# A change to a kernel

A Trainium2 kernel in raw Bass. Each change is traced through the code before it is run; then its result is given, and at the end why.

## The inputs

From the reference program:

~~~python
kernel_name = 'mk_vit_tower_postln_d1_tok_img1024_r4_b4d672'
~~~

The reference program's inputs, by name, type and shape:

~~~text
x: float32 [128, 3, 84, 84]
L0_tok_pixel_masks: float32 [4, 1, 168, 168]
L0_tok_conv_w: float32 [256, 3, 14, 14]
L0_tok_class_emb: float32 [256]
L0_tok_la_ln_q_g: float32 [256]
L0_tok_la_ln_q_b: float32 [256]
L0_tok_la_wq: float32 [256, 256]
L0_tok_la_ln_kv_g: float32 [256]
L0_tok_la_ln_kv_b: float32 [256]
L0_tok_la_wkv: float32 [256, 512]
L0_tok_la_proj_w: float32 [256, 256]
L0_tok_la_proj_b: float32 [256]
L0_tok_ga_ln_q_g: float32 [256]
L0_tok_ga_ln_q_b: float32 [256]
L0_tok_ga_wq: float32 [256, 256]
L0_tok_ga_ln_kv_g: float32 [256]
L0_tok_ga_ln_kv_b: float32 [256]
L0_tok_ga_wkv: float32 [256, 512]
L0_tok_ga_proj_w: float32 [256, 256]
L0_tok_ga_proj_b: float32 [256]
L0_tok_mod_w: float32 [256, 256]
L0_tok_mod_b: float32 [256]
L0_attn_Wq: float32 [256, 256]
L0_attn_bq: float32 [256]
L0_attn_Wk: float32 [256, 256]
L0_attn_bk: float32 [256]
L0_attn_Wv: float32 [256, 256]
L0_attn_bv: float32 [256]
L0_attn_rel_emb: float32 [16, 1023]
L0_ffn_W1: float32 [8, 256, 1024]
L0_ffn_b1: float32 [8, 1024]
L0_ffn_W2: float32 [8, 1024, 256]
L0_ffn_b2: float32 [8, 256]
L0_ffn_Wg: float32 [256, 8]
L0_ffn_bg: float32 [8]
~~~

## The kernel

This version passes the check below. Parts that the changes do not touch are left out, as marked.

~~~python
from contextlib import ExitStack
import concourse.bass as bass
from concourse import mybir
ALU = mybir.AluOpType
ACT = mybir.ActivationFunctionType
F32 = mybir.dt.float32
F32R = mybir.dt.float32r
U32 = mybir.dt.uint32
AX_X = mybir.AxisListType.X
EPS = 1e-5
def build(nc, x, conv_w, class_emb, q_g, q_b, wq, kv_g, kv_b, wkv, proj_w, proj_b, gq_g, gq_b, gwq,
          gkv_g, gkv_b, gwkv, gproj_w, gproj_b, mod_w, mod_b, aWq, abq, aWk, abk, aWv, abv, rel,
          W1, b1, W2, b2, Wg, bg, out):
    B, CIN, IMG, _ = x.shape
    C = conv_w.shape[0]
    PS = conv_w.shape[2]
    P = 128
    KC = C // P
    GRID = IMG // PS
    CS = 3
    NW = (GRID // CS) ** 2
    NP = CS * CS
    NT = NW * NP
    H8 = 8
    DH = C // H8
    T = NW + 1
    H16 = rel.shape[0]
    DK = C // H16
    E, _, HID = W1.shape
    J = HID // P
    assert B == P and C == 256 and GRID == 2 * CS and NW == 4 and E == 8
    LINES = CIN * PS
    CL = P // PS
    K = CL * PS
    NK = -(-LINES // CL)
    START = [min(k * CL, LINES - CL) for k in range(NK)]
    OVER = ((NK - 1) * CL - START[-1]) * PS
    CW = C + 2
    GROUPS = [(0, 3), (3, NK)]
    TOK = T * P
# ... lines 41 to 51 stand in the diff
    BANKS = -(-T // 2)
    with ExitStack() as ctx:
        def sb(name, shape, dt=F32):
            return ctx.enter_context(nc.sbuf_tensor(name, shape, dt))
        def sem(name):
            return ctx.enter_context(nc.semaphore(name))
        psum = ctx.enter_context(nc.psum_tensor("psum", [P, 8, 512], F32))
        PATCH_BANK = (0, 1, 2)
        CONV_BANK = (3, 4)
# ... lines 61 to 66 stand in the diff
        GATE_BANK = 7
        BIAS_BANK = 6
        ident = sb("ident", [P, P])
        minus_half = sb("minus_half", [P, 16])
        iota8i = sb("iota8i", [P, E], mybir.dt.int32)
        iota8 = sb("iota8", [P, E])
        wg_sb = sb("wg_sb", [P, KC, E])
        zeros = sb("zeros", [P, C])
        all_ones = sb("all_ones", [P, P])
        before = sb("before", [P, P])
        spare_i = sb("spare_i", [P, T], mybir.dt.int32)
        spare = sb("spare", [P, T])
        blocks_i = sb("blocks_i", [1, MAX_BLOCKS], mybir.dt.int32)
        block_no = sb("block_no", [1, MAX_BLOCKS])
        qkv_w = sb("qkv_w", [P, KC, 3 * C])
        rows_in = sb("rows_in", [E * J + 2 * KC, P])
        cols = sb("cols", [P, E * J + 2 * KC])
# ... lines 84 to 97 left out
        bn = sb("bn", [P, T, 6])
        mv = sb("mv", [P, T, 2])
        ve = sb("ve", [P, T])
        rs = sb("rs", [P, T])
# ... lines 102 to 104 left out
        hs = sb("hs", [P, T, C])
# ... lines 106 to 150 left out
        kvb_wide = sbs("kvb_wide", [P, KC, P])
        gwq_sb = sbs("gwq_sb", [P, KC, C])
        row["gq_g"] = sbs("row_gq_g", [P, C])
        row["gq_b"] = sbs("row_gq_b", [P, C])
        class_ln = sbs("class_ln", [P, C])
        start_memory.close()
        prod = sbt("prod", [P, NP, C])
        gkv_sb = sbt("gkv_sb", [P, NW, H8 + C])
        local = sbt("local", [P, 2, C])
        tokenizer_memory.close()
        w1_raw = sb("w1_raw", [P, KC, HID])
        w2_raw = sb("w2_raw", [P, J, C])
        w1_hi, w1_lo, w2_hi, w2_lo = [], [], [], []
        for u in range(2):
            for parts, name, shape in ((w1_hi, "w1_hi", [P, KC, HID]), (w1_lo, "w1_lo", [P, KC, HID]),
                                       (w2_hi, "w2_hi", [P, J, C]), (w2_lo, "w2_lo", [P, J, C])):
                parts.append(sb(f"{name}{u}", shape, F32R))
# ... lines 168 to 174 stand in the diff
        xt_lo = sb("xt_lo", [P, KC, TOK], F32R)
        g8 = sb("g8", [P, 6, T, E])
        gt = sb("gt", [P, 10, T])
        top_at = sb("top_at", [P, T, E], U32)
        gates = sb("gates", [P, T, E])
        gates_t = sb("gates_t", [T * E, P])
        b2_wide = sb("b2_wide", [T * E, T, C])
        choice = sb("choice", [P, 2, T, E])
        chosen = sb("chosen", [P, T + 1, E])
        later = sb("later", [P, E, E])
        need = sb("need", [P, 6, E])
        place = sb("place", [P, T, E])
        placed = sb("placed", [P, 2, T, E])
        found = sb("found", [P, 4, 2, T])
        row_to = sb("row_to", [P, 2, T], U32)
        row_from = sb("row_from", [P, 2, T], U32)
        passed = sb("passed", [1, MAX_BLOCKS, E])
# ... lines 192 to 201 left out
        fin = h1
# ... lines 203 to 235 left out
        result_copied = sem("result_copied")
        var_done = sem("var_done")
        rstd_done = sem("rstd_done")
        last_rstd_done = sem("last_rstd_done")
        redln_done = sem("redln_done")
        redp_done = sem("redp_done")
        pool_scored = sem("pool_scored")
        pool_weighed = sem("pool_weighed")
        shifted = sem("shifted")
        exp_done = sem("exp_done")
        probs_done = sem("probs_done")
        agg_done = sem("agg_done")
        local_done = sem("local_done")
        kvln_done = sem("kvln_done")
        class_ln_done = sem("class_ln_done")
        class_keys_done = sem("class_keys_done")
        gagg_done = sem("gagg_done")
        token_done = sem("token_done")
# ... lines 254 to 260 stand in the diff
        xt_copied = sem("xt_copied")
        xt_turned = sem("xt_turned")
        xt_split = sem("xt_split")
        gate_scored = sem("gate_scored")
        gates_done = sem("gates_done")
        gates_turned = sem("gates_turned")
        gates_t_copied = sem("gates_t_copied")
        zeros_made = sem("zeros_made")
        chosen_made = sem("chosen_made")
        ranked = sem("ranked")
        rows_found = sem("rows_found")
        x_cleared = sem("x_cleared")
        rows_sent = sem("rows_sent")
        x_loaded = [sem(f"x_loaded_{u}") for u in range(2)]
        x_turned = sem("x_turned")
        xb_hi_done = sem("xb_hi_done")
        xb_split = sem("xb_split")
# ... lines 278 to 288 left out
        w_lo_done = sem("w_lo_done")
        hidden_done = sem("hidden_done")
        relu_done = sem("relu_done")
        h_hi_done = sem("h_hi_done")
        h_split = sem("h_split")
        hidden_used = sem("hidden_used")
        acc_ready = sem("acc_ready")
        fin_done = sem("fin_done")
        dve_chain = sem("dve_chain")
        pool_chain = sem("pool_chain")
        RED, QUERY, SCORE, WEIGH, SUM, PROJ = 10, 11, 13, 16, 18, 21
        LOCAL_STEP = (23, 32, 41, 50)
        MOD_STEP = (24, 33, 42, 51)
        GKV_STEP = (25, 34, 43, 52)
        TOKEN_STEP = (26, 35, 44, 53)
        QKV_STEP = (41, 43, 45, 54)
        TAKE_STEP = (44, 46, 47, 56)
# ... lines 306 to 312 stand in the diff
        SPLIT0 = NT + 2
        STEPS = CLASSO + 6
        def extras(s):
            found = [(kind, w) for w in range(NW) for kind, at in
                     (("query", QUERY), ("proj", PROJ)) if s == NP * w + at]
            found += [(kind, w) for kind, steps in (("gkv", GKV_STEP), ("mod", MOD_STEP), ("qkv", QKV_STEP))
                      for w in range(NW) if s == steps[w]]
            if s == CLASSQ:
                found.append(("gquery", 0))
            if s == CLASSO:
                found.append(("gproj", 0))
            if s == CLASSO + 3:
                found.append(("qkv", NW))
            return found
        turn_order = []
        result_order = []
        for s in range(STEPS):
            if 0 <= s - KV_LAG < NT:
                turn_order.append(("kv", s - KV_LAG))
            if 0 <= s - KV_LAG - 1 < NT:
                result_order.append(("kv", s - KV_LAG - 1, 0))
            for kind, w in extras(s - 1):
                result_order.append((kind, w, 0))
                if kind == "qkv":
                    result_order.append((kind, w, 1))
            turn_order += extras(s)
        kv_turns = [sum(k == "kv" for k, _ in turn_order[:i]) for i in range(len(turn_order) + 1)]
        plain_turns = [i - n for i, n in enumerate(kv_turns)]
        def copied(kind, w, part=0):
            return result_order.index((kind, w, part)) + 1
        def slot_of(t):
            w, n = divmod(t, NP)
            return n // CS, ((w % 2) * CS + n % CS) * PS
        VAR_ORDER = [found for s in range(STEPS) for found in
# ... lines 347 to 353 stand in the diff
        x_rows = nc.dram_tensor("x_rows", [SPARE + TOK, C], F32, kind="Internal").ap()
        y_rows = nc.dram_tensor("y_rows", [SPARE, C], F32, kind="Internal").ap()
        LATE = 26
        POOL_PAIRS = 3
        def pairs_step(w):
            return PAIR_STEP[w] if w < NW else CLASSO + 5
        def pair_products(eng, w, own, a, b):
            if own:
                return eng.tensor_tensor(prod[:, 0:w + 1, :], akv[:, T - 1 - w:T, 0:C],
                                         aq[:, w, :].unsqueeze(1).broadcast_to([P, w + 1, C]), ALU.mult)
            return eng.tensor_tensor(prod[:, w + 1 + a:w + 1 + b, :], aq[:, a:b, :],
                                     akv[:, T - 1 - w, 0:C].unsqueeze(1).broadcast_to([P, b - a, C]), ALU.mult)
        def chunk(h, j):
            return h[:, j % 4 // 2, j % 2 * HALF:j % 2 * HALF + BLOCK]
        def weigh_tokens(eng, i):
            return eng.tensor_tensor(att_prod[:, i].rearrange("p j (h d) -> p j h d", h=H16),
                                     akv[:, :, C:2 * C].rearrange("p j (h d) -> p j h d", h=H16),
                                     att_s[:, 1, i].rearrange("p h j -> p j h").unsqueeze(3).broadcast_to(
                                         [P, T, H16, DK]), ALU.mult)
        block = ctx.enter_context(nc.Block())
        @block.sync
        def _(sp):
# ... lines 376 to 397 left out
            for n, src in enumerate((abq, abk, abv)):
# ... lines 399 to 413 left out
            def load_weights(k, e, first=False):
                for n, (raw, rows, loaded) in enumerate(((w1_raw, w1_rows, w1_loaded), (w2_raw, w2_rows, w2_loaded))):
# ... lines 416 to 463 left out
        def _(act):
# ... lines 465 to 470 left out
            def patch_highs(t):
                if t >= 2:
                    act.wait_ge(conv_done, t - 1)
                for g, (a, b) in enumerate(GROUPS):
# ... lines 475 to 478 left out
            def copy_centred(t):
                act.wait_ge(conv_done, t + 1)
                if t >= CEN_RING:
                    act.wait_ge(turned, turn_order.index(("kv", t - CEN_RING)) + 1)
# ... lines 483 to 490 left out
            def copy_turned(item):
                i = turn_order.index(item)
                act.wait_ge(turned, i + 1)
                if item[0] == "kv":
                    if item[1] >= 2:
                        act.wait_ge(projected, result_order.index(("kv", item[1] - 2, 0)) + 1)
# ... lines 497 to 500 left out
            def copy_result(kind, w, part):
                i = result_order.index((kind, w, part))
                act.wait_ge(projected, i + 1)
                src = psum[:, RESULT_BANK[i % 2], :]
                if kind == "kv":
# ... lines 506 to 509 left out
                    nc.scalar.activation(kv[:, v % 2, n, :], src, ACT.Copy).then_inc(result_copied, 1)
                elif kind == "query":
                    nc.scalar.activation(q_sb[:, w % 2, :], src[:, 0:C], ACT.Copy, scale=C ** -0.5
                                         ).then_inc(result_copied, 1)
                elif kind == "gquery":
                    nc.scalar.activation(gq_sb[:], src[:, 0:C], ACT.Copy, scale=C ** -0.5).then_inc(result_copied, 1)
                elif kind == "gkv":
                    nc.scalar.activation(gkv_sb[:, w, :], src[:, 0:H8 + C], ACT.Copy).then_inc(result_copied, 1)
                elif kind == "qkv":
# ... lines 519 to 521 left out
                    nc.scalar.activation(dst, src[:, 0:dst.shape[1]], ACT.Copy).then_inc(result_copied, 1)
                else:
                    nc.scalar.activation(res[:, ("proj", "mod", "gproj").index(kind), :], src[:, 0:C],
                                         ACT.Copy).then_inc(result_copied, 1)
            for s in range(STEPS):
# ... lines 527 to 537 left out
                for kind, w in extras(s - 1):
                    copy_result(kind, w, 0)
                    if kind == "qkv":
                        copy_result(kind, w, 1)
                for item in extras(s):
                    copy_turned(item)
                for w in range(NW):
                    if s == NP * w + SCORE + 2:
                        act.wait_ge(shifted, w + 1)
                        nc.scalar.activation(score[:, 2], score[:, 1], ACT.Exp).then_inc(exp_done, 1)
                if SPLIT0 <= s < SPLIT0 + J:
                    j = s - SPLIT0
                    act.wait_ge(w1_loaded if j < J // 2 else w2_loaded, 16)
                    raw, hi, _ = piece(j)
                    nc.scalar.activation(hi(0), raw, ACT.Copy).then_inc(w_hi_done, 1)
                if s == GATT:
                    act.wait_ge(shifted, NW + 1)
# ... lines 555 to 561 stand in the diff
                nc.scalar.activation(xt_f[:, :, i * P:(i + 1) * P], src, ACT.Copy).then_inc(xt_copied, 1)
            act.wait_ge(shifted, NW + 3)
            nc.scalar.activation(g8[:, 2], g8[:, 1], ACT.Exp).then_inc(exp_done, 1)
            def relu(j):
                act.wait_ge(hidden_done, j + 1)
                if j >= 2:
                    act.wait_ge(h_split, j - 1)
                b = HIDDEN_BANK[j % 2]
                nc.scalar.activation(h_f[:, j % 2, :].rearrange("p (a t) -> p a t", a=2),
                                     psum[:, b:b + 2, 0:HALF], ACT.Relu,
                                     bias=b1_cols[:, DENSE, j:j + 1]).then_inc(relu_done, 1)
            def block_relu(k, e, j):
                act.wait_ge(hidden_done, J * k + j + 1)
                act.wait_ge(h_split, J * k + j - 3)
                nc.scalar.activation(chunk(h_f, j), psum[:, j % 4, 0:BLOCK], ACT.Relu,
                                     bias=b1_cols[:, bass.ds(e, 1), j]).then_inc(relu_done, 1)
            def split_high(k, u, j):
# ... lines 579 to 627 left out
        def _(pe):
            pe.wait_ge(ident_made, 1)
            pe.wait_ge(first_loaded, 16)
            for k in range(NK):
                for h in range(KC):
                    last = nc.tensor.transpose(psum[0:K, k, h * P:(h + 1) * P],
                                               conv_raw[:, h, START[k] * PS:START[k] * PS + K], ident[:])
            last.then_inc(conv_w_turned, 1)
            pe.wait_ge(early_loaded, 16 * 3)
            n = E * J + 2 * KC
            nc.tensor.transpose(psum[:, RESULT_BANK[0], 0:n], rows_in[:], ident[0:n, 0:n]).then_inc(cols_turned, 1)
            def kv_bias_product():
                pe.wait_ge(kvb_widened, 1)
                pe.wait_ge(wkv_loaded, 16)
                for k in range(KC):
                    last = nc.tensor.matmul(psum[:, RESULT_BANK[1], :], kvb_wide[:, k, :], wkv_raw[:, k, :],
                                            start=(k == 0), stop=(k == KC - 1))
                last.then_inc(kv_bias_made, 1)
            def turn_patches(t):
                pe.wait_ge(patches_gathered, t + 1)
                for g, (a, b) in enumerate(GROUPS):
# ... lines 649 to 653 left out
                    for k in range(a, b):
                        last = nc.tensor.transpose(psum[0:K, bank, (k - a) * P:(k - a + 1) * P],
                                                   patches[:, t % 3, START[k] * PS:START[k] * PS + K], ident[:])
                    last.then_inc(patch_turned, 1)
            def convolve(t):
# ... lines 659 to 668 left out
                for m, (p, w) in enumerate(passes):
                    last = nc.tensor.matmul(dst, p, w, start=(m == 0), stop=(m == len(passes) - 1))
                last.then_inc(conv_done, 1)
            def turn(item):
                i = turn_order.index(item)
# ... lines 674 to 699 left out
                else:
                    pe.wait_ge(token_done, w + 1)
                    src = hs[:, w, :]
                for k in range(KC):
                    last = nc.tensor.transpose(psum[:, TURN_BANK, k * P:(k + 1) * P],
                                               src[:, k * P:(k + 1) * P], ident[:])
                last.then_inc(turned, 1)
            def project(kind, w, part):
                i = result_order.index((kind, w, part))
                ti = turn_order.index((kind, w))
                pe.wait_ge(turn_copied, ti + 1)
                if i >= 2:
                    pe.wait_ge(result_copied, i - 1)
# ... lines 713 to 736 left out
                for m, (p, m_w) in enumerate(passes):
                    last = nc.tensor.matmul(psum[:, bank, 0:width], p, m_w, start=(m == 0),
                                            stop=(m == len(passes) - 1))
                last.then_inc(projected, 1)
            def keep_warm(n):
                for _ in range(n):
                    nc.tensor.matmul(psum[:, WARM_BANK, 0:P], ident[:], ident[:], start=True, stop=True)
            for s in range(STEPS):
                if s < NT:
                    turn_patches(s)
                if s == 0:
                    kv_bias_product()
                if s == CLASSQ:
                    pe.wait_ge(late_loaded, 16 * LATE)
                if 0 <= s - KV_LAG < NT:
                    turn(("kv", s - KV_LAG))
                if 0 <= s - 1 < NT:
                    convolve(s - 1)
                if 0 <= s - KV_LAG - 1 < NT:
                    project("kv", s - KV_LAG - 1, 0)
                for kind, w in extras(s - 1):
                    project(kind, w, 0)
                    if kind == "qkv":
                        project(kind, w, 1)
                for item in extras(s):
# ... lines 762 to 780 stand in the diff
                    pe.wait_ge(xt_split, n - 2)
                for k in range(KC):
# ... lines 783 to 795 stand in the diff
                    pe.wait_ge(relu_done, j - 1)
                b = HIDDEN_BANK[j % 2]
                cut = slice(j * P, (j + 1) * P)
                passes = [(w, xt) for k in range(KC) for w, xt in
                          ((w1_hi[0][:, k, cut], xt_hi[:, k, :]), (w1_hi[0][:, k, cut], xt_lo[:, k, :]),
                           (w1_lo[0][:, k, cut], xt_hi[:, k, :]))]
                for m, (w, xt) in enumerate(passes):
                    for a in range(2):
                        last = nc.tensor.matmul(psum[:, b + a, 0:HALF], w, xt[:, a * HALF:(a + 1) * HALF],
                                                start=(m == 0), stop=(m == len(passes) - 1))
                last.then_inc(hidden_done, 1)
            def outer(j):
                pe.wait_ge(h_split, j + 1)
                if j == 0:
                    pe.wait_ge(pool_lo_done, J)
                for i in range(T):
                    dst = psum[:, EXPERT_BANK + i // 2, (i % 2) * C:(i % 2 + 1) * C]
# ... lines 813 to 815 left out
                    for m, (h, w) in enumerate(passes):
                        last = nc.tensor.matmul(dst, h, w, start=(j == 0 and m == 0 and i % 2 == 0),
                                                stop=(j == J - 1 and m == 2), skip_group_check=True)
                last.then_inc(hidden_used, 1)
            def turn_tokens(b, u):
                pe.wait_ge(x_loaded[u], 8 * b + 16 - 8 * u)
                for k in range(KC):
                    for a in range(2):
                        last = nc.tensor.transpose(psum[:, GATE_BANK, k * BLOCK + a * P:k * BLOCK + (a + 1) * P],
                                                   x_block[:, u, a, k * P:(k + 1) * P], ident[:])
                last.then_inc(x_turned, 1)
            def block_hidden(b, u, j):
# ... lines 828 to 836 left out
                for m, (w, xt) in enumerate(passes):
                    last = nc.tensor.matmul(psum[:, j % 4, 0:BLOCK], w, xt, start=(m == 0), stop=(m == len(passes) - 1))
                last.then_inc(hidden_done, 1)
            def block_outer(b, u, j):
# ... lines 841 to 846 left out
                for a in range(2):
                    cut = slice(a * P, (a + 1) * P)
                    for m, (h, w) in enumerate(((h_hi, w2_hi), (h_hi, w2_lo), (h_lo, w2_hi))):
                        last = nc.tensor.matmul(psum[:, EXPERT_BANK + u, a * C:(a + 1) * C], chunk(h, j)[:, cut],
                                                w[w_u][:, j, :], start=(j == 0 and m == 0 and a == 0),
                                                stop=(j == J - 1 and m == 2), skip_group_check=True)
                last.then_inc(hidden_used, 1)
# ... lines 854 to 858 left out
            def rank_tokens():
                pe.wait_ge(chosen_made, 1)
                for n in range(T + 1):
                    last = nc.tensor.matmul(psum[:, GATE_BANK, n * E:(T + 1) * E], before[:] if n == 0 else all_ones[:],
                                            chosen[:, 0:T + 1 - n, :].rearrange("p t e -> p (t e)"),
                                            start=(n == 0), stop=(n == T), skip_group_check=True)
                last.then_inc(ranked, 1)
            pe.wait_ge(pool_lo_done, J // 2)
            hidden(0)
            for j in range(1, J):
# ... lines 869 to 872 left out
                if j == 3:
                    pe.wait_ge(gates_done, 1)
                    pe.wait_ge(rows_found, 1)
                    nc.tensor.transpose(psum[0:T * E, GATE_BANK, 0:P], gates.rearrange("p t e -> p (t e)"), ident[:]
# ... lines 877 to 913 left out
        def _(pool):
            chain = [0]
            def link(ins):
                chain[0] += 1
                ins.then_inc(pool_chain, 1)
                pool.wait_ge(pool_chain, chain[0])
            link(nc.gpsimd.memset(ident[:], 0.0))
            nc.gpsimd.affine_select(out=ident[:], in_=ident[:], compare_op=ALU.not_equal, fill=1.0, base=0,
# ... lines 922 to 935 left out
            def power(dst, src, done):
                nc.gpsimd.tensor_tensor(dst, src, minus_half[:, 0:src.shape[1]], ALU.pow).then_inc(done, 1)
# ... lines 938 to 958 left out
            for k in range(KC):
                last = nc.gpsimd.tensor_copy(kvb_wide[:, k, :], kvb_cols[:, k:k + 1].broadcast_to([P, P]))
            last.then_inc(kvb_widened, 1)
            for s in range(STEPS):
# ... lines 963 to 966 left out
                for w in range(NW):
                    at = s - NP * w
                    if at == RED:
                        pool.wait_ge(var_done, VAR_ORDER.index(("red", w)) + 1)
                        if w < NW - 1:
                            power(rstd[:, w, :], var_eps[:, w, :], rstd_done)
                        else:
                            power(rstd[:, w, NP:], var_eps[:, w, NP:], rstd_done)
                            power(rstd[:, w, 0:NP], var_eps[:, w, 0:NP], last_rstd_done)
# ... lines 976 to 983 left out
                    if at == SCORE:
                        pool.wait_ge(result_copied, copied("query", w))
                        pool.wait_ge(result_copied, copied("kv", NP * w + NP - 1))
# ... lines 987 to 994 left out
                    if at == WEIGH:
                        pool.wait_ge(probs_done, w + 1)
# ... lines 997 to 1001 left out
                    if s == LOCAL_STEP[w]:
                        pool.wait_ge(var_done, VAR_ORDER.index(("local", w)) + 1)
                        power(rs[:, w:w + 1], ve[:, w:w + 1], rstd_done)
                for w in range(1, T):
                    if s == pairs_step(w):
                        pool.wait_ge(qkv_done, w + 1)
                        pool.wait_ge(pairs_scored, w)
                        pool.wait_ge(agg_done, sum(NP * v + SUM + 1 < s for v in range(NW)))
                        if GATT < s:
                            pool.wait_ge(gagg_done, 1)
                        pair_products(nc.gpsimd, w, False, max(0, w - POOL_PAIRS), w).then_inc(pool_paired, 1)
                if s == CLASSQ - 1:
                    pool.wait_ge(var_done, VAR_ORDER.index(("class", 0)) + 1)
                    power(rs[:, NW:T], ve[:, NW:T], rstd_done)
                if SPLIT0 <= s < SPLIT0 + J:
                    j = s - SPLIT0
# ... lines 1018 to 1030 stand in the diff
            for b in range(BANKS):
                cut = slice(2 * b, min(2 * b + 2, T))
                nc.gpsimd.tensor_copy(acc[:, cut, :], h1[:, cut, :]).then_inc(acc_ready, 1)
            def split_low(k, u, j):
                raw, hi, lo = piece(j)
                pool.wait_ge(w_hi_done, J * k + j + 1)
                nc.gpsimd.tensor_tensor(lo(u), raw, hi(u).bitcast(F32), ALU.subtract).then_inc(pool_lo_done, 1)
            for j in (0, 2):
                split_low(1, 1, j)
            pool.wait_ge(rows_found, 1)
            pool.wait_ge(x_cleared, 16)
            for k in range(2):
                for i in range(T):
                    nc.gpsimd.indirect_dma_start(x_rows, bass.IndirectOffsetOnAxis(ap=row_to[:, k, i:i + 1], axis=0),
                                                 h1[:, i, :], None).then_inc(rows_sent, 16)
            for j in (4, 6):
                split_low(1, 1, j)
# ... lines 1048 to 1056 left out
            link(nc.gpsimd.tensor_tensor(ve[:, 0:1], all_ones[:, 0:1], all_ones[:, 0:1], ALU.mult))
            pool.wait_ge(rows_found, 2)
            for i in range(T):
                for k in range(2):
                    nc.gpsimd.indirect_dma_start(att_prod[:, i, k, :], None, y_rows,
                                                 bass.IndirectOffsetOnAxis(ap=row_from[:, k, i:i + 1], axis=0)
                                                 ).then_inc(rows_fetched[i], 16)
            pool.wait_ge(var_done, VAR_ORDER.index("output") + 1)
            power(rs[:, 0:T - 1], ve[:, 0:T - 1], rstd_done)
            pool.wait_ge(var_done, VAR_ORDER.index("output_last") + 1)
            power(rs[:, T - 1:T], ve[:, T - 1:T], rstd_done)
        @block.vector
        def _(dve):
            chain = [0]
            def link(ins):
                chain[0] += 1
                return ins.then_inc(dve_chain, 1)
            def settle():
                dve.wait_ge(dve_chain, chain[0])
# ... lines 1076 to 1087 left out
            link(V.tensor_tensor(conv_lo[0:K, :, C:CW], mean_twice, conv_hi[0:K, :, C:CW].bitcast(F32), ALU.subtract))
            for k in range(NK):
                dve.wait_ge(conv_hi_done, k + 1)
                V.scalar_tensor_tensor(out=conv_lo[0:K, k, 0:C], in0=psum[0:K, k, 0:C],
                                       scalar=conv_mean[0:K, 1, k:k + 1], in1=conv_hi[0:K, k, 0:C].bitcast(F32),
                                       op0=ALU.add, op1=ALU.subtract).then_inc(conv_w_centred, 1)
# ... lines 1094 to 1097 left out
            def split_wkv():
# ... lines 1099 to 1103 left out
                for k in range(KC):
                    last = V.scalar_tensor_tensor(out=wkv_lo[:, k, :], in0=wkv_raw[:, k, :], scalar=kvg_cols[:, k:k + 1],
                                                  in1=wkv_hi[:, k, :].bitcast(F32), op0=ALU.mult, op1=ALU.subtract)
                last.then_inc(wkv_split, 1)
            def patch_lows(t):
                for g, (a, b) in enumerate(GROUPS):
                    dve.wait_ge(patch_hi_done, 2 * t + g + 1)
                    V.tensor_tensor(patch_lo[0:K, t % 2, a:b, :],
                                    psum[0:K, PATCH_BANK[(2 * t + g) % 3], 0:(b - a) * P].rearrange(
                                        "p (k t) -> p k t", t=P),
                                    patch_hi[0:K, t % 2, a:b, :].bitcast(F32), ALU.subtract).then_inc(patch_lo_done, 1)
            def turn_low(t):
                dve.wait_ge(turn_copied, turn_order.index(("kv", t)) + 1)
                V.tensor_tensor(turn_lo[:, t % 2, :], psum[:, TURN_BANK, 0:C], turn_hi[:, t % 2, :].bitcast(F32),
                                ALU.subtract).then_inc(turn_lo_done, 1)
            def layer_norm_stats(src, i):
                link(V.bn_stats(bn[:, i, :], src))
                settle()
                link(V.bn_aggr(mv[:, i, :], bn[:, i, :]))
                settle()
                V.tensor_scalar(ve[:, i:i + 1], mv[:, i, 1:2], EPS, None, ALU.add).then_inc(var_done, 1)
            def layer_norm(dst, src, i, gain, bias, done):
                link(V.tensor_scalar(work[:], src, mv[:, i, 0:1], rs[:, i:i + 1], ALU.subtract, ALU.mult))
# ... lines 1127 to 1130 left out
            def reduced_query(w):
                dve.wait_ge(rstd_done, VAR_ORDER.index(("red", w)) + 1)
# ... lines 1133 to 1148 left out
            def softmax_shift(w):
# ... lines 1150 to 1159 left out
                V.tensor_tensor(score[:, 1], score[:, 0], stat8[:, 0, :].unsqueeze(1).broadcast_to([P, NP, H8]),
                                ALU.subtract).then_inc(shifted, 1)
            def softmax_weights(w):
# ... lines 1163 to 1170 left out
                V.tensor_tensor(probe[:, 1], probe[:, 0], rstd[:, w, 0:NP].unsqueeze(2).broadcast_to([P, NP, H8]),
                                ALU.mult).then_inc(probs_done, 1)
            def weigh_values(w, c):
                n = slice(3 * c, 3 * c + 3)
                dve.wait_ge(probs_done, w + 1)
# ... lines 1176 to 1195 left out
            def take_qkv(w):
                dve.wait_ge(result_copied, copied("qkv", w, 1))
# ... lines 1198 to 1218 left out
            for s in range(STEPS):
# ... lines 1220 to 1225 left out
                if s == CLASSQ - 1:
                    dve.wait_ge(late_loaded, 16 * LATE)
                    layer_norm_stats(row["class"][:], NW)
                if s == CLASSQ + 4:
                    dve.wait_ge(result_copied, copied("gquery", 0))
                    for k in range(KC):
# ... lines 1232 to 1234 left out
                        last = V.tensor_reduce(gwv_sb[:, k, 0:H8], work[:].rearrange("p (h d) -> p h d", h=H8), AX_X, ALU.add)
                        if k < KC - 1:
                            link(last)
                    last.then_inc(class_keys_done, 1)
                    dve.wait_ge(class_keys_done, 1)
                if s == CLASSQ:
                    dve.wait_ge(rstd_done, VAR_ORDER.index(("class", 0)) + 1)
                    layer_norm(class_ln[:], row["class"][:], NW, row["gq_g"][:], row["gq_b"][:], class_ln_done)
                for w in range(NW):
                    at = s - NP * w
                    if at == RED:
# ... lines 1246 to 1249 left out
                        link(V.tensor_scalar(var_eps[:, w, 0:NP], sumsq[:, w, 0:NP], 1.0 / C, EPS, ALU.mult, ALU.add))
                        settle()
                        V.tensor_scalar(var_eps[:, w, NP:NP + 1], sumsq[:, w, NP:NP + 1], 1.0 / (C * NP * NP), EPS,
                                        ALU.mult, ALU.add).then_inc(var_done, 1)
                    if at == RED + 1:
                        reduced_query(w)
                    if at == SCORE:
                        dve.wait_ge(result_copied, copied("query", w))
# ... lines 1258 to 1277 left out
                    if s == LOCAL_STEP[w]:
                        dve.wait_ge(result_copied, copied("proj", w))
# ... lines 1280 to 1282 left out
                        layer_norm_stats(local[:, w % 2, :], w)
                    if s == LOCAL_STEP[w] + 1:
                        dve.wait_ge(rstd_done, VAR_ORDER.index(("local", w)) + 1)
                        layer_norm(kvln[:], local[:, w % 2, :], w, row["gkv_g"][:], row["gkv_b"][:], kvln_done)
                    if s == TOKEN_STEP[w]:
                        dve.wait_ge(result_copied, copied("mod", w))
                        V.tensor_tensor(hs[:, w, :], res[:, 1, :], row["mod_b"][:], ALU.add).then_inc(token_done, 1)
                    if s == TAKE_STEP[w]:
                        take_qkv(w)
                if s == GATT:
                    dve.wait_ge(result_copied, copied("gkv", NW - 1))
# ... lines 1294 to 1297 left out
                    V.tensor_tensor(gscore[:, 1], scores, gstat[:, 0, :].unsqueeze(1).broadcast_to([P, NW, H8]),
                                    ALU.subtract).then_inc(shifted, 1)
# ... lines 1300 to 1304 left out
                    V.tensor_tensor(gprob[:], gscore[:, 2], gstat[:, 2, :].unsqueeze(1).broadcast_to([P, NW, H8]),
                                    ALU.mult).then_inc(probs_done, 1)
                    dve.wait_ge(probs_done, NW + 1)
# ... lines 1308 to 1313 left out
                if s == CLASSO + 2:
                    dve.wait_ge(result_copied, copied("gproj", 0))
                    link(V.tensor_tensor(work[:], res[:, 2, :], row["gproj_b"][:], ALU.add))
                    settle()
                    V.tensor_tensor(hs[:, NW, :], work[:], row["class"][:], ALU.add).then_inc(token_done, 1)
# ... lines 1319 to 1322 left out
                        score_pairs(w)
            settle()
            dve.wait_ge(pairs_scored, T)
            over_keys = [P, T, H16, T]
            for k in range(T):
                link(V.scalar_tensor_tensor(out=att_s[:, 0, k], in0=att_raw[:, k], scalar=DK ** -0.5,
                                            in1=rel_rows[:, :, k:k + T], op0=ALU.mult, op1=ALU.add))
            settle()
            link(V.tensor_reduce(att_m[:, 0], att_s[:, 0], AX_X, ALU.max))
            settle()
            V.tensor_tensor(att_s[:, 1], att_s[:, 0], att_m[:, 0].unsqueeze(3).broadcast_to(over_keys),
                            ALU.subtract).then_inc(shifted, 1)
            dve.wait_ge(exp_done, NW + 2)
            link(V.tensor_reduce(att_m[:, 1], att_s[:, 2], AX_X, ALU.add))
            settle()
            link(V.reciprocal(att_m[:, 2], att_m[:, 1]))
            settle()
# ... lines 1340 to 1386 stand in the diff
                link(V.tensor_reduce(gt[:, 0], g8[:, 0], AX_X, ALU.max))
                settle()
                V.tensor_tensor(g8[:, 1], g8[:, 0], gt[:, 0].unsqueeze(2).broadcast_to(per_token), ALU.subtract
                                ).then_inc(shifted, 1)
            def gate_probs():
                dve.wait_ge(exp_done, NW + 3)
                link(V.tensor_reduce(gt[:, 1], g8[:, 2], AX_X, ALU.add))
                settle()
                link(V.reciprocal(gt[:, 2], gt[:, 1]))
                settle()
                link(V.tensor_tensor(g8[:, 3], g8[:, 2], gt[:, 2].unsqueeze(2).broadcast_to(per_token), ALU.mult))
                settle()
                for i in range(T):
                    link(V.max(g8[:, 4, i], g8[:, 3, i]))
                settle()
            def gate_choice():
                for i in range(T):
                    link(V.max_index(top_at[:, i], g8[:, 4, i], g8[:, 3, i]))
                V.tensor_tensor(gt[:, 5], g8[:, 4, :, 1], g8[:, 4, :, 0], ALU.subtract).then_inc(shifted, 1)
# ... lines 1406 to 1484 left out
            def split_hidden(j):
# ... lines 1486 to 1490 left out
                V.tensor_tensor(h_lo[:, j % 2, :], h_f[:, j % 2, :], h_hi[:, j % 2, :].bitcast(F32), ALU.subtract
                                ).then_inc(h_split, 1)
            def split_low(k, u, j):
# ... lines 1494 to 1498 left out
                V.tensor_tensor(lo(u), raw, hi(u).bitcast(F32), ALU.subtract).then_inc(w_lo_done, 1)
            def block_split(k, j):
# ... lines 1501 to 1504 left out
                V.tensor_tensor(chunk(h_lo, j), chunk(h_f, j), chunk(h_hi, j).bitcast(F32), ALU.subtract
                                ).then_inc(h_split, 1)
            def tokens_low(b, u):
                dve.wait_ge(xb_hi_done, b + 1)
                V.tensor_tensor(xb_lo[:, u], psum[:, GATE_BANK, :].rearrange("p (k t) -> p k t", k=KC),
                                xb_hi[:, u].bitcast(F32), ALU.subtract).then_inc(xb_split, 1)
# ... lines 1511 to 1529 left out
            def beside(n):
                if n in (5, J + 2, J + 6):
                    r = (5, J + 2, J + 6).index(n)
# ... lines 1533 to 1579 left out
            for i in range(T):
                dve.wait_ge(rows_fetched[i], 2 * 16)
                for k in range(2):
                    link(V.scalar_tensor_tensor(out=acc[:, i, :], in0=att_prod[:, i, k, :], scalar=found[:, 3, k, i:i + 1],
                                                in1=acc[:, i, :], op0=ALU.mult, op1=ALU.add))
                    settle()
                link(V.bn_stats(bn[:, i, :], acc[:, i, :]))
                settle()
                link(V.bn_aggr(mv[:, i, :], bn[:, i, :]))
                if i == T - 2:
                    settle()
                    V.tensor_scalar(ve[:, 0:T - 1], mv[:, 0:T - 1, 1], EPS, None, ALU.add).then_inc(var_done, 1)
            settle()
            V.tensor_scalar(ve[:, T - 1:T], mv[:, T - 1:T, 1], EPS, None, ALU.add).then_inc(var_done, 1)
            dve.wait_ge(rstd_done, VAR_ORDER.index("output") + 1)
            for i in range(T):
                if i == T - 1:
                    dve.wait_ge(rstd_done, VAR_ORDER.index("output_last") + 1)
                V.tensor_scalar(fin[:, i, :], acc[:, i, :], mv[:, i, 0:1], rs[:, i:i + 1], ALU.subtract, ALU.mult
# ... lines 1599 to 1624 left out
~~~

## The check

Each version is built for the chip and then run in the instruction-level simulator with its race detector on. The run must end, and the outputs must be finite and agree with the reference within bounds. A version can fail by a data race, a semaphore race, a deadlock, NaN or inf, wrong values, a read of memory that it has not written, or a refusal by the build. The simulator fills memory that was never written with NaN and refuses most reads of bytes that still belong to an earlier tile.

## Change 1, to the kernel above

~~~diff
--- before.py
+++ after.py
@@ -41,11 +41,7 @@
     HALF = TOK // 2
     KV_LAG = 2
     CEN_RING = KV_LAG + 1
-    POOL_QUERIES = (1, 0)
-    DVE_QUERIES = (2, 3, 4)
-    PE_SUMS = (2, 1, 0)
-    DVE_SUMS = (3, 4)
-    XT_ORDER = (1, 2, 3, 4, 0)
+    ATT_ORDER = tuple(range(T))
     BLOCK = 2 * P
     MAX_BLOCKS = 2 * T * P // BLOCK + E - 1
     SPARE = MAX_BLOCKS * BLOCK
@@ -61,6 +57,7 @@
         TURN_BANK = 5
         RESULT_BANK = (6, 7)
         WARM_BANK = 3
+        SUM_BANK = (6, 7, 0, 1, 2)
         XT_BANK = (4, 5, 6)
         HIDDEN_BANK = (0, 2)
         EXPERT_BANK = 4
@@ -168,7 +165,6 @@
         att_prod = sb("att_prod", [P, T, T, C])
         att_s = sb("att_s", [P, 3, T, H16, T])
         att_m = sb("att_m", [P, 3, T, H16])
-        att_o = sb("att_o", [P, len(DVE_SUMS), C])
         h1 = sb("h1", [P, T, C])
         xt_f = sb("xt_f", [P, KC, TOK])
         xt_hi = sb("xt_hi", [P, KC, TOK], F32R)
@@ -254,7 +250,6 @@
         qkv_done = sem("qkv_done")
         pool_paired = sem("pool_paired")
         pairs_scored = sem("pairs_scored")
-        pool_valued = sem("pool_valued")
         dve_valued = sem("dve_valued")
         values_summed = sem("values_summed")
         h1_done = sem("h1_done")
@@ -306,7 +301,6 @@
         PAIR_STEP = (47, 51, 51, 57)
         WARM = {50: 4, 51: 4, 52: 4, 53: 6, 54: 6, 55: 4, 57: 4, 58: 4}
         WARM_ATTEND = 28
-        WARM_TURN = 12
         CLASSQ = 8
         GATT = GKV_STEP[NW - 1] + 1
         CLASSO = GATT + 2
@@ -347,7 +341,7 @@
                      [("class", 0)] * (s == CLASSQ - 1)
                      + [("red", w) for w in range(NW) if s == NP * w + RED]
                      + [("local", w) for w in range(NW) if s == LOCAL_STEP[w]]]
-        VAR_ORDER += ["attention", "attention_last", "output", "output_last"]
+        VAR_ORDER += [("attention", i) for i in ATT_ORDER] + ["output", "output_last"]
         DENSE = E - 2
         COUNT = MAX_BLOCKS
         PAIRS = (MAX_BLOCKS + 1) // 2
@@ -555,7 +549,7 @@
                     nc.scalar.activation(gscore[:, 2], gscore[:, 1], ACT.Exp).then_inc(exp_done, 1)
             act.wait_ge(shifted, NW + 2)
             nc.scalar.activation(att_s[:, 2], att_s[:, 1], ACT.Exp).then_inc(exp_done, 1)
-            for n, i in enumerate(XT_ORDER):
+            for n, i in enumerate(ATT_ORDER):
                 act.wait_ge(xt_turned, n + 1)
                 src = psum[:, XT_BANK[n % 3], 0:C].rearrange("p (k t) -> p k t", k=KC)
                 nc.scalar.activation(xt_hi[:, :, i * P:(i + 1) * P], src, ACT.Copy)
@@ -762,19 +756,19 @@
                     turn(item)
                 keep_warm(WARM.get(s, 0))
             keep_warm(WARM_ATTEND)
-            for n, i in enumerate(PE_SUMS):
-                if i in POOL_QUERIES:
-                    pe.wait_ge(pool_valued, POOL_QUERIES.index(i) + 1)
-                else:
-                    pe.wait_ge(dve_valued, DVE_QUERIES.index(i) + 1)
+            def sum_tokens(n):
+                i = ATT_ORDER[n]
                 pe.wait_ge(token_done, T)
-                nc.tensor.matmul(psum[:, n, 0:C], ident[:], hs[:, i, :], start=True, stop=False)
+                if n < 2:
+                    pe.wait_ge(result_copied, len(result_order))
+                nc.tensor.matmul(psum[:, SUM_BANK[n], 0:C], ident[:], hs[:, i, :], start=True, stop=False)
+                pe.wait_ge(dve_valued, n + 1)
                 for j in range(T):
-                    last = nc.tensor.matmul(psum[:, n, 0:C], ident[:], att_prod[:, i, j, :], start=False,
+                    last = nc.tensor.matmul(psum[:, SUM_BANK[n], 0:C], ident[:], att_prod[:, i, j, :], start=False,
                                             stop=(j == T - 1))
                 last.then_inc(values_summed, 1)
-            keep_warm(WARM_TURN)
-            for n, i in enumerate(XT_ORDER):
+            def turn_attended(n):
+                i = ATT_ORDER[n]
                 pe.wait_ge(h1_done, n + 1)
                 if n >= 3:
                     pe.wait_ge(xt_copied, n - 2)
@@ -783,13 +777,31 @@
                     last = nc.tensor.transpose(psum[:, XT_BANK[n % 3], k * P:(k + 1) * P],
                                                h1[:, i, k * P:(k + 1) * P], ident[:])
                 last.then_inc(xt_turned, 1)
-            pe.wait_ge(xt_copied, T)
-            for i in range(T):
+            def score_gate(n):
+                i = ATT_ORDER[n]
+                pe.wait_ge(xt_copied, n + 1)
+                if n == 0:
+                    pe.wait_ge(h1_done, 2)
                 for k in range(KC):
                     last = nc.tensor.matmul(psum[:, GATE_BANK, i * E:(i + 1) * E],
                                             xt_f[:, k, i * P:(i + 1) * P], wg_sb[:, k, :],
-                                            start=(k == 0), stop=(k == KC - 1))
-            last.then_inc(gate_scored, 1)
+                                            start=(n == 0 and k == 0), stop=(k == KC - 1), skip_group_check=True)
+                last.then_inc(gate_scored, 1)
+            sum_tokens(0)
+            sum_tokens(1)
+            sum_tokens(2)
+            turn_attended(0)
+            sum_tokens(3)
+            turn_attended(1)
+            sum_tokens(4)
+            score_gate(0)
+            turn_attended(2)
+            score_gate(1)
+            turn_attended(3)
+            score_gate(2)
+            turn_attended(4)
+            score_gate(3)
+            score_gate(4)
             pe.wait_ge(xt_split, T)
             def hidden(j):
                 if j >= 2:
@@ -1018,13 +1030,9 @@
                     raw, hi, lo = piece(j)
                     pool.wait_ge(w_hi_done, j + 1)
                     nc.gpsimd.tensor_tensor(lo(0), raw, hi(0).bitcast(F32), ALU.subtract).then_inc(pool_lo_done, 1)
-            pool.wait_ge(probs_done, NW + 2)
-            for i in POOL_QUERIES:
-                weigh_tokens(nc.gpsimd, i).then_inc(pool_valued, 1)
-            pool.wait_ge(var_done, VAR_ORDER.index("attention") + 1)
-            power(rs[:, 1:T], ve[:, 1:T], rstd_done)
-            pool.wait_ge(var_done, VAR_ORDER.index("attention_last") + 1)
-            power(rs[:, 0:1], ve[:, 0:1], rstd_done)
+            for i in ATT_ORDER:
+                pool.wait_ge(var_done, VAR_ORDER.index(("attention", i)) + 1)
+                power(rs[:, i:i + 1], ve[:, i:i + 1], rstd_done)
             pool.wait_ge(h1_done, T)
             nc.gpsimd.memset(chosen[:, T, :], 0.0)
             nc.gpsimd.memset(b2_wide[:], 0.0).then_inc(b2_cleared, 1)
@@ -1340,47 +1348,46 @@
             V.tensor_tensor(att_s[:, 1], att_s[:, 2], att_m[:, 2].unsqueeze(3).broadcast_to(over_keys),
                             ALU.mult).then_inc(probs_done, 1)
             dve.wait_ge(probs_done, NW + 2)
-            for i in DVE_QUERIES:
-                weigh_tokens(V, i).then_inc(dve_valued, 1)
-            for n, i in enumerate(DVE_SUMS):
-                dve.wait_ge(dve_valued, DVE_QUERIES.index(i) + 1)
-                link(V.tensor_tensor(att_prod[:, i, 0:2, :], att_prod[:, i, 0:2, :], att_prod[:, i, 2:4, :], ALU.add))
-            a, b = DVE_SUMS[0], DVE_SUMS[-1] + 1
-            dve.wait_ge(token_done, T)
-            link(V.tensor_tensor(att_o[:], att_prod[:, a:b, 4, :], hs[:, a:b, :], ALU.add))
-            for j in range(2):
-                settle()
-                link(V.tensor_tensor(att_o[:], att_o[:], att_prod[:, a:b, j, :], ALU.add))
-            settle()
-            def attended(i):
-                return psum[:, PE_SUMS.index(i), 0:C] if i in PE_SUMS else att_o[:, DVE_SUMS.index(i), :]
-            def stats(i):
-                if i in PE_SUMS:
-                    dve.wait_ge(values_summed, PE_SUMS.index(i) + 1)
-                link(V.bn_stats(bn[:, i, :], attended(i)))
-                settle()
-                link(V.bn_aggr(mv[:, i, :], bn[:, i, :]))
-            for i in DVE_SUMS + PE_SUMS[:-1]:
-                stats(i)
-            settle()
-            V.tensor_scalar(ve[:, 1:T], mv[:, 1:T, 1], EPS, None, ALU.add).then_inc(var_done, 1)
-            stats(0)
-            settle()
-            V.tensor_scalar(ve[:, 0:1], mv[:, 0:1, 1], EPS, None, ALU.add).then_inc(var_done, 1)
-            dve.wait_ge(rstd_done, VAR_ORDER.index("attention") + 1)
-            for n, i in enumerate(XT_ORDER):
-                if i == 0:
-                    dve.wait_ge(rstd_done, VAR_ORDER.index("attention_last") + 1)
-                V.tensor_scalar(h1[:, i, :], attended(i), mv[:, i, 0:1], rs[:, i:i + 1], ALU.subtract, ALU.mult
-                                ).then_inc(h1_done, 1)
-            for n, i in enumerate(XT_ORDER):
+            def weigh(n):
+                weigh_tokens(V, ATT_ORDER[n]).then_inc(dve_valued, 1)
+            def stats(n):
+                i = ATT_ORDER[n]
+                dve.wait_ge(values_summed, n + 1)
+                layer_norm_stats(psum[:, SUM_BANK[n], 0:C], i)
+            def normalise(n):
+                i = ATT_ORDER[n]
+                dve.wait_ge(rstd_done, VAR_ORDER.index(("attention", i)) + 1)
+                V.tensor_scalar(h1[:, i, :], psum[:, SUM_BANK[n], 0:C], mv[:, i, 0:1], rs[:, i:i + 1],
+                                ALU.subtract, ALU.mult).then_inc(h1_done, 1)
+            def split_tokens(n):
+                i = ATT_ORDER[n]
                 dve.wait_ge(xt_copied, n + 1)
                 V.tensor_tensor(xt_lo[:, :, i * P:(i + 1) * P],
                                 psum[:, XT_BANK[n % 3], 0:C].rearrange("p (k t) -> p k t", k=KC),
                                 xt_hi[:, :, i * P:(i + 1) * P].bitcast(F32), ALU.subtract).then_inc(xt_split, 1)
+            weigh(0)
+            weigh(1)
+            weigh(2)
+            stats(0)
+            weigh(3)
+            normalise(0)
+            stats(1)
+            weigh(4)
+            normalise(1)
+            stats(2)
+            split_tokens(0)
+            stats(3)
+            normalise(2)
+            normalise(3)
+            split_tokens(1)
+            stats(4)
+            split_tokens(2)
+            normalise(4)
+            split_tokens(3)
+            split_tokens(4)
             per_token = [P, T, E]
             def gate_logits():
-                dve.wait_ge(gate_scored, 1)
+                dve.wait_ge(gate_scored, T)
                 link(V.tensor_tensor(g8[:, 0], psum[:, GATE_BANK, 0:T * E].rearrange("p (t e) -> p t e", e=E),
                                      row["bg"][:].unsqueeze(1).broadcast_to(per_token), ALU.add))
                 settle()
~~~

### Trace

1. The hunks, in order.
   - Constants: the five query and sum tuples become `ATT_ORDER = tuple(range(T))`, that is (0, 1, 2, 3, 4).
   - New `SUM_BANK = (6, 7, 0, 1, 2)`.
   - `att_o`, `pool_valued` and `WARM_TURN` go.
   - `VAR_ORDER` gets five attention entries instead of two.
   - ACT: the turned-token loop follows `ATT_ORDER`.
   - PE: `sum_tokens`, `turn_attended` and `score_gate` are interleaved over banks 6, 7, 0, 1, 2, then 4, 5, 6, and gate bank 7. `gate_scored` now counts to 5.
   - Pool: two weighings go, and five one-column powers replace two wide ones.
   - DVE: `weigh`, `stats`, `normalise` and `split_tokens` are interleaved; `gate_logits` waits for `gate_scored` 5.

2. Removed names. `att_o`, `pool_valued` and the old tuples appear in printed lines only where the diff removes or replaces them. Removing `att_o` frees 2 × 256 × 4 = 2048 bytes per partition. `T` is assigned before `ATT_ORDER`.

3. Semaphore counts of the statistics. Each `layer_norm_stats` adds one to `var_done`, and each Pool `power(rs[:, i:i + 1], ...)` adds one to `rstd_done`. With base V entries before attention, token i is entry V + i + 1 on both. DVE calls `stats` in order 0..4, and Pool loops in the same order. "output" becomes V + 6, and its wait uses `VAR_ORDER.index`, so it shifts too. Closed: one increment per entry.

4. Could the interleaving deadlock? By hand:
   - DVE `weigh(0..2)` brings `dve_valued` to 3, so PE runs sums 0, 1, 2.
   - `turn_attended(0)` needs `h1_done` 1. DVE reaches `normalise(0)` after `stats(0)` (`values_summed` 1), `weigh(3)` and Pool's power 0.
   - `sum_tokens(3)` needs `dve_valued` 4, already issued. `turn_attended(1)` needs `h1_done` 2: `stats(1)`, `weigh(4)`, `normalise(1)`, none of which needs a later PE item.
   - `sum_tokens(4)` needs `dve_valued` 5. `score_gate(0)` needs `xt_copied` 1 and `h1_done` 2.
   - `turn_attended(2)` needs `h1_done` 3. Before `normalise(2)` DVE runs `split_tokens(0)` (`xt_copied` 1, from turn 0) and `stats(3)` (`values_summed` 4). Both PE items precede it.
   - `turn_attended(3)` needs `h1_done` 4 and split 1; DVE has both without anything later.
   - `turn_attended(4)` needs `h1_done` 5. `normalise(4)` follows `stats(4)` and `split_tokens(2)`, the latter on `xt_copied` 3 from turn 2.
   - Gates 3 and 4 need `xt_copied` 4 and 5; splits 3 and 4 need the same.

   ACT takes `xt_turned` 1..5 in order. No cycle appears.

5. Banks 6 and 7 at entry. They are `RESULT_BANK`, and the seed matmul is issued before the `dve_valued` wait. Might ACT still be copying the last projection? For n = 0 and 1 the code has `pe.wait_ge(result_copied, len(result_order))`. Every result item gives one increment in `copy_result`; the last `extras` are at `CLASSO + 3`, copied at `CLASSO + 4`, below `STEPS = CLASSO + 6`. The count is reachable, and meeting it means all copies are finished.

6. Banks 0, 1, 2 at entry. Their seed also precedes `dve_valued`, for example n = 4. The last earlier readers are `patch_highs` and `patch_lows`. `sum_tokens(2)` is issued after the `dve_valued` 1 and 2 waits of sums 0 and 1, and those DVE instructions follow every patch step in the program. `patch_lows` itself waits on `patch_hi_done`, so ACT's reads are behind it; convolution of the same patches sits between on PE, though its waits are in left-out lines. The Trainium skill's PSUM page says VectorE is strict FIFO and that matmuls complete in program order. No overlap with the seed is found.

7. Bank 6 is used again as `XT_BANK[2]`. Does `turn_attended(2)` overwrite sum 0 while DVE reads it? It waits `h1_done` 3, and the first of those increments is `normalise(0)`, the last reader of sum 0. `stats(0)` settled earlier. Closed by `pe.wait_ge(h1_done, n + 1)`.

8. Bank 7 is shared by sum 1 and the gate scores. The first gate matmul waits only `xt_copied` 1 for its data, but the added `if n == 0: pe.wait_ge(h1_done, 2)` puts `normalise(1)` behind it. `gate_logits` reads after `gate_scored` 5, so no PE write to bank 7 from these groups is still open.

9. Gate flags. `start=(n == 0 and k == 0)` clears bank 7's bits once. The old form restarted each group; now token 1's first matmul has no start. The Trainium skill's PSUM page says that such a matmul overwrites where the bit is clear and adds where it is set. Columns 0..7 are set by token 0; 8..15 are still clear at token 1, k = 0, so it overwrites, and k = 1 adds. Tokens 2..4 follow on disjoint columns. Sum 1's stale bits are cleared by token 0. Other banks are not in that zero region.

10. Each sum bank. The seed has `start=True` with `hs[:, i, :]`, then five adds. Each bank holds one group, and nothing else starts in it meanwhile: sums 0..4 are in 6, 7, 0, 1, 2, while turns 0 and 1 are in 4 and 5. `hs` is ready at `token_done` 5, four window tokens and the class token.

11. XT rings. n = 3 reuses bank 4 after `xt_copied` 1 and `xt_split` 1; n = 4 reuses bank 5 after 2 and 2. `split_tokens` waits `xt_copied` n + 1, so ACT and DVE do not read one bank together. `hidden(0)` on banks 0 and 1 follows `xt_split` 5, and turn 4 already needed `h1_done` 5, so sums 2..4 are released.

12. Scalars across engines. Pool writes `rs[:, 3]` while DVE may read `rs[:, 2]`: separate bytes. `normalise` reads `mv` that was settled before `ve`, and `rs` after `rstd_done`. The dropped Pool wait on `probs_done` guarded only the removed weighings. `minus_half[:, 0:1]` fits a one-column source.

13. Operand legality. `bn_stats` and `tensor_scalar` read one PSUM tensor; `split_tokens` has one PSUM and one SBUF input, within the one-PSUM-input limit in the Trainium skill. Pool touches SBUF only. All `att_prod` writes are now on DVE, and PE reads each after `dve_valued` n + 1.

14. Weighing: no fault was found. The riskiest access is the gate score into bank 7 over sum 1, closed by `pe.wait_ge(h1_done, 2)`; next is the early seed into banks 6 and 7, closed by the full `result_copied` count. The unprinted convolution waits leave a small doubt. The forecast is a pass.

Verdict before the run: it passes the check (chance of passing: 90 in 100).

### Result

The version passed the check. It also gave the right result on a Trainium2 chip.

## Why change 1 passed

A near version failed with a data race:

~~~text
PsumBankConflict: PSUM bank conflict (core 0): PE WRITE(psum) and the earlier Activation READ(psum) both use PSUM bank 6, partitions 0-31, and nothing orders them: the earlier instruction is Activation instruction #286 and engine PE is only synchronized with Activation instructions through #285.
Prior Instruction I-975 : ACT Activation wait:S[qkv_done]>=4 out=[dt.float32@qkv_res_set:[[768, 128], [1, 512]]] in=[dt.float32@psum_set+3072:[[4096, 128], [1, 512]], 0, 1, 0] func=ActivationFunctionType.Copy  update:S[result_copied]++1
[cut]
~~~

From that version to this one:

~~~diff
--- before.py
+++ after.py
@@ -760,4 +760,6 @@
                 i = ATT_ORDER[n]
                 pe.wait_ge(token_done, T)
+                if n < 2:
+                    pe.wait_ge(result_copied, len(result_order))
                 nc.tensor.matmul(psum[:, SUM_BANK[n], 0:C], ident[:], hs[:, i, :], start=True, stop=False)
                 pe.wait_ge(dve_valued, n + 1)
~~~

The place most likely to break was the seed matmul, which moved ahead of `pe.wait_ge(dve_valued, n + 1)` and into `SUM_BANK` 6 and 7. Those are also `RESULT_BANK`, from which ACT copies projections.

`result_order` has 64 items. Its last two, the two parts of ("qkv", NW), are indices 62 and 63, in banks 6 and 7. `project` waits `result_copied` only to `i - 1`, so the last projection leaves PE sure of 62 copies, not of the last two. `token_done` T does not help: its fifth increment comes at `CLASSO + 2`, before those results exist.

The line `pe.wait_ge(result_copied, len(result_order))` under `if n < 2` closes this. The near version lacks exactly those two lines. Its message names a PE write against an ACT read in bank 6, a 512-wide Copy updating `result_copied`, with PE synchronised only through the instruction before it. Offset 3072 fp32 is bank 6, so the copy is likely item 62.

The rule is in the message and agrees with the Trainium skill's PSUM page: two engines must not touch one bank and quadrant unordered. The earlier kernel wrote its sums to banks 0 to 2.

The trace in hindsight. The forecast was right. Step 5 decided it, asking about ACT's last copy and closing it with the added wait.

Step 1, "two wide ones": one was `rs[:, 1:T]`, four columns, the other `rs[:, 0:1]`, already one. Step 13, "All `att_prod` writes are now on DVE": the weighings are, but Pool's later `indirect_dma_start(att_prod[:, i, k, :], ...` also writes it.

Step 8 credits the `h1_done` 2 wait; `turn_attended(1)` had already made PE wait for it.

Step 6 rested partly on left-out convolution waits. The pass settles that doubt for the simulator's run, and the chip gave the right result.

To carry over. When a matmul is moved ahead of its data wait or into banks used earlier, check that PE has waited for the last reader of each bank. A ring that waits two items back leaves its final two copies uncovered.
